# A change to a kernel

A Trainium2 kernel in raw Bass. Each change is traced through the code before it is run; then its result is given, and at the end why.

## The inputs

From the reference program:

~~~python
kernel_name = 'mk_macaron_d2_jaxref_r8_13ceb9'
~~~

The reference program's inputs, by name, type and shape:

~~~text
L0_attn_x: float32 [8, 256, 128]
L0_attn_w_qkv: float32 [384, 128]
L0_attn_b_qkv: float32 [384]
L0_attn_w_lepe: float32 [128, 1, 3]
L0_attn_b_lepe: float32 [128]
L0_ffn_router_w: float32 [64, 128]
L0_ffn_w_gate: float32 [64, 128, 96]
L0_ffn_w_up: float32 [64, 128, 96]
L0_ffn_w_down: float32 [64, 96, 128]
L0_ffn_ws_gate_up: float32 [128, 192]
L0_ffn_ws_down: float32 [96, 128]
L1_attn_Wq: float32 [128, 1024]
L1_attn_bq: float32 [1024]
L1_attn_Wk: float32 [128, 1024]
L1_attn_Wv: float32 [128, 1024]
L1_attn_Wproj: float32 [1024, 128]
L1_attn_bproj: float32 [128]
L1_attn_Wr: float32 [128, 160]
L1_attn_br: float32 [160]
L1_attn_b_nd: float32 [10, 128]
L1_ffn_Wg: float32 [128, 8]
L1_ffn_bg: float32 [8]
L1_ffn_W1: float32 [8, 128, 512]
L1_ffn_b1: float32 [8, 512]
L1_ffn_W2: float32 [8, 512, 128]
L1_ffn_b2: float32 [8, 128]
~~~

## The kernel

This version passes the check below. Parts that the changes do not touch are left out, as marked.

~~~python
from contextlib import ExitStack
import numpy as np
import concourse.bass as bass
from concourse import mybir
F32 = mybir.dt.float32
BF16 = mybir.dt.bfloat16
F16 = mybir.dt.float16
I32 = mybir.dt.int32
F32R = mybir.dt.float32r
ALU = mybir.AluOpType
ACT = mybir.ActivationFunctionType
AX = mybir.AxisListType
ds = bass.ds
P = 128
BATCH = 8
SEQ = 256
TOKENS = BATCH * SEQ
# ... lines 18 to 24 left out
CH = H1 // 2
# ... lines 26 to 29 left out
    def __init__(self, sem, start=0):
        self.sem, self.n = sem, start
# ... lines 32 to 35 left out
class Core:
    def __init__(self, nc, ctx):
        self.nc, self.ctx, self.sem_ctx = nc, ctx, ctx
        self.stage_sems = []
        self.indirect_sems = [ctx.enter_context(nc.semaphore(f"indirect{i}")) for i in range(12)]
# ... lines 41 to 43 left out
    def sem(self, name):
        s = self.sem_ctx.enter_context(self.nc.semaphore(name))
        self.stage_sems.append(s)
        return s
    def indirect(self, totals):
        own = [(self.indirect_sems[i], self.indirect_counts[i]) for i in range(len(totals))]
        for i, n in enumerate(totals):
            self.indirect_counts[i] += n
        return own
    def wait_input(self, eng, q):
        eng.wait_ge(self.input_loaded[q], 16)
class Front:
    K, ROW, REGION = 2, 132, TOKENS
# ... lines 57 to 61 left out
    PASSES = 2 * TOKENS // P + E1 - 1
    TILES_OUT = E1 * TOKENS // P + E1 - 1
    def __init__(self, core, name, ctx, w, fills):
        nc = core.nc
        sb = lambda n, s, d=F32: ctx.enter_context(nc.sbuf_tensor(f"{name}_{n}", s, d))
        sem = lambda n: core.sem(f"{name}_{n}")
        K, group = self.K, self.group
        self.core, self.w, self.fills = core, w, fills
# ... lines 70 to 91 left out
        self.both = sb("both", [P, TILES])
# ... lines 93 to 123 left out
    def number(self, pool, g):
        K, G = self.K, self.group
# ... lines 126 to 129 left out
    def scatter(self, pool, g):
        for k in range(self.K):
            for t in range(self.group):
                at = self.slot[:, k, self.group * g + t:self.group * g + t + 1]
                pool.indirect_dma_start(self.slots_dram[:, :], bass.IndirectOffsetOnAxis(ap=at, axis=0),
# ... lines 135 to 150 left out
        G, core = self.group, self.core
# ... lines 152 to 236 left out
    def double(self, act, g):
        act.wait_ge(self.xn_ready, self.group * (g + 1))
        act.activation(self.rows[:, g, 1, :, 0:P], self.rows[:, g, 0, :, 0:P], ACT.Copy).then_inc(self.rows_doubled, 1)
class Early:
# ... lines 241 to 245 left out
        self.core = core
# ... lines 247 to 254 left out
    def place(self, ctx, w):
        sb = lambda n, s, d=F32: ctx.enter_context(self.core.nc.sbuf_tensor(f"early_{n}", s, d))
        self.w = w
        self.wq, self.wk, self.wv = ([sb(f"{n}_{part}", [P, H1 * D1]) for part in ("high", "rest")]
                                     for n in ("wq", "wk", "wv"))
        self.wr = [sb(f"wr_{part}", [P, 2, 2, 64]) for part in ("high", "rest")]
        self.wp = sb("wp", [P, CH, P])
        self.bq = sb("bq", [P, 2, CH])
# ... lines 263 to 295 left out
    def sync(self, sp):
# ... lines 297 to 300 left out
        sp.dma_start(self.wp[:, :, :], w["Wproj"].rearrange("(c p) n -> p c n", p=P)).then_inc(self.loaded, 16)
# ... lines 302 to 309 left out
    def scalar(self, act):
        act.wait_ge(self.loaded, self.LOADS * 16)
        act.wait_ge(self.zeroed, 4)
        for raw, parts in self.cuts:
            high_part(lambda out, in_: act.activation(out, in_, ACT.Copy), parts[0], raw).then_inc(self.w_high, 1)
# ... lines 315 to 323 left out
        self.core = core
# ... lines 325 to 362 left out
        for i, last in ((0, 0), (1, P - 1)):
# ... lines 364 to 418 left out
    sem, before = sent
# ... lines 420 to 424 left out
    core.x = ctx.enter_context(nc.sbuf_tensor("x", [P, TILES, P], F32))
    core.ident = ctx.enter_context(nc.sbuf_tensor("ident", [P, P], F32))
    core.identb = ctx.enter_context(nc.sbuf_tensor("identb", [P, P], BF16))
    core.tri = ctx.enter_context(nc.sbuf_tensor("tri", [P, P], BF16))
    core.before = ctx.enter_context(nc.sbuf_tensor("before", [P, P], BF16))
    core.ones = ctx.enter_context(nc.sbuf_tensor("ones", [P, P], BF16))
    core.psum = ctx.enter_context(nc.psum_tensor("psum", [P, 8, 512], F32))
    core.bank = [core.psum[:, i, :] for i in range(8)]
    core.const_filled = core.sem("const_filled")
    core.const_ready = core.sem("const_ready")
# ... lines 435 to 448 left out
class LayerNorm:
    def __init__(self, core, ctx, name, xn=None, padded=False):
        nc = core.nc
        self.core, self.padded = core, padded
        sb = lambda n, s, d=F32: ctx.enter_context(nc.sbuf_tensor(f"{name}_{n}", s, d))
        self.xn = sb("xn", [P, TILES, P]) if xn is None else xn
        self.xnT = sb("xnT", [P, BATCH, SEQ + 2] if padded else [P, TOKENS])
# ... lines 456 to 507 left out
    def take_quarter(self, act, q):
        act.wait_ge(self.turned, q + 1)
        if self.padded:
            act.activation(self.xnT[:, 2 * q:2 * q + 2, 1:SEQ + 1], self.ps[q].rearrange("p (b n) -> p b n", n=SEQ),
                           ACT.Copy).then_inc(self.xnT_ready, 1)
        else:
            act.activation(self.xnT[:, 512 * q:512 * q + 512], self.ps[q][:, :], ACT.Copy).then_inc(self.xnT_ready, 1)
# ... lines 515 to 523 left out
class QuarterNorm(LayerNorm):
    def __init__(self, core, ctx, name, banks, padded=False):
        super().__init__(core, ctx, name, padded=padded)
        nc = core.nc
        sb = lambda n: ctx.enter_context(nc.sbuf_tensor(f"{name}_{n}", [P, TILES], F32))
# ... lines 529 to 538 left out
    def moments_of(self, dve, first, end):
        own = slice(first, end)
# ... lines 541 to 543 left out
        dve.tensor_scalar(self.ve[:, own], self.mean_var[:, own, 1], EPS, None, ALU.add).then_inc(self.var_ready, 1)
    def roots(self, dve, first, end, n):
        own = slice(first, end)
        rstd, t, ve = self.rstd[:, own], self.newton[:, own], self.ve[:, own]
        self.guess(dve, first, end, n)
        for _ in range(3):
# ... lines 550 to 552 left out
    def guess(self, dve, first, end, n):
        own = slice(first, end)
        half, rstd = self.newton[:, own].bitcast(I32), self.rstd[:, own].bitcast(I32)
        dve.wait_ge(self.var_ready, n)
        self.step(dve, dve.tensor_scalar(half, self.ve[:, own].bitcast(I32), 1, None, ALU.logical_shift_right))
        self.step(dve, dve.tensor_scalar(rstd, half, -1.0, float(0x5F3759DF), ALU.mult, ALU.add))
    def refine(self, pool, step, first, end):
        own = slice(first, end)
        rstd, t, ve = self.rstd[:, own], self.newton[:, own], self.ve[:, own]
        for _ in range(3):
# ... lines 563 to 566 left out
    def shifts(self, dve, first, end):
        own = slice(first, end)
        dve.scalar_tensor_tensor(self.shift[:, own], self.mean_var[:, own, 0], -1.0, self.rstd[:, own], ALU.mult,
# ... lines 570 to 584 left out
def mixture_one(core, name, ctx, w):
    nc = core.nc
    sb = lambda n, s, d=F32: ctx.enter_context(nc.sbuf_tensor(f"{name}_{n}", s, d))
    bank = core.bank
    K = Front.K
    SLOTS = P
    PASSES, ROW = Front.PASSES, Front.ROW
    FIRST = -(-(K * TOKENS // 2 - E1 * (SLOTS - 1)) // SLOTS)
    YBUF = 10
    WBUF = 3
    GROUPS = ((0, 1), (1, 2), (2, 4), (4, FIRST), (FIRST, FIRST + 1), (FIRST + 1, FIRST + 3), (FIRST + 3, FIRST + 6),
              (FIRST + 6, FIRST + 12), (FIRST + 12, FIRST + 20), (FIRST + 20, PASSES))
# ... lines 597 to 631 left out
    sem = lambda n: core.sem(f"{name}_{n}")
# ... lines 633 to 657 left out
    def sync(sp):
# ... lines 659 to 670 left out
        def read(first, end, numbers):
            for g, (a, b) in enumerate(GROUPS):
                for i in range(max(a, first), min(b, end)):
                    at = numbers[i - first] if i - first < len(numbers) else number(i)
                    sp.dma_start(xin[:, i:i + 1, :], regions[:, ds(at, 1), :]).then_inc(x_loaded[g], 16)
        sp.wait_ge(at_ready, 1)
        numbers = [number(i) for i in range(FIRST)]
        wait_sent(sp, first_sent, Front.HALF_SENT)
        read(0, FIRST, numbers)
        sp.wait_ge(at_ready, 2)
        numbers = [number(i) for i in range(FIRST, FIRST + EARLY)]
        wait_sent(sp, second_sent, Front.HALF_SENT)
        read(FIRST, PASSES, numbers)
# ... lines 684 to 719 left out
    def tensor(pe):
# ... lines 721 to 744 left out
        def warm():
            for _ in range(WARM):
                pe.matmul(bank[3], core.ones[:, :], some, start=True, stop=True)
        warm()
        def turn(i):
            g = next(g for g, (_, end) in enumerate(GROUPS) if i < end)
# ... lines 751 to 775 left out
        for i in range(PASSES):
            last_of_wave = i + 1 in (FIRST, PASSES)
# ... lines 778 to 780 left out
            if i not in (0, FIRST):
# ... lines 782 to 787 left out
    def scalar(act):
        def take(g):
# ... lines 790 to 792 left out
            act.activation(fr.xnT[:, :], bank[g], ACT.Copy).then_inc(fr.xnT_ready, 1)
# ... lines 794 to 815 left out
        for q in (2, 3):
            act.wait_ge(back_loaded[q], 16)
            for k in range(K):
                for t in range(4 * q, 4 * q + 4):
                    act.activation(back[:, t, k, :], back[:, t, k, :], ACT.Copy,
                                   scale=weight[:, k, t:t + 1]).then_inc(back_scaled, 1)
    def vector(dve):
# ... lines 823 to 835 left out
        def places_in_list(first, n):
            own = slice(first, first + n)
            step(dve.tensor_tensor(tile_cmp[:, own, :], bcast(tile_number[:, 0:n], E1),
                                   end_tile[:, :].unsqueeze(1).to_broadcast([P, n, E1]), ALU.is_ge))
            dve.tensor_reduce(tile_sum[:, own], tile_cmp[:, own, :], AX.X, ALU.add)
            step(dve.tensor_tensor(tile_pick[:, own, :], tile_cmp[:, own, :],
                                   gap[:, :].unsqueeze(1).to_broadcast([P, n, E1]), ALU.mult))
            step(dve.tensor_reduce(tile_skip[:, own], tile_pick[:, own, :], AX.X, ALU.add))
        def whole_tiles():
# ... lines 845 to 851 left out
            places_in_list(0, FIRST)
            dve.tensor_copy(tile_expert[:, 0:FIRST], tile_sum[0:1, 0:FIRST]).then_inc(experts_ready, 1)
            dve.tensor_tensor(tile_at[:, 0:FIRST], tile_skip[0:1, 0:FIRST], tile_number[0:1, 0:FIRST],
                              ALU.add).then_inc(at_ready, 1)
            step(dve.tensor_scalar(first_tile[:, :], first_tile[:, :], -1.0, float(FIRST), ALU.mult, ALU.add))
            step(dve.scalar_tensor_tensor(taken[:, 0:E1], first_tile[:, :], 0.0, tiles_of[:, :], ALU.max, ALU.min))
        def other_tiles():
            n, own = PASSES - FIRST, slice(FIRST, PASSES)
# ... lines 860 to 867 left out
            places_in_list(FIRST, n)
            step(dve.tensor_scalar(tile_sum[:, own], tile_sum[:, own], float(E1 - 1), None, ALU.min))
            dve.tensor_copy(tile_expert[:, own], tile_sum[0:1, own]).then_inc(experts_ready, 1)
            dve.scalar_tensor_tensor(tile_at[:, own], tile_skip[0:1, own], taken[0:1, 0:1], tile_number[0:1, 0:n],
# ... lines 872 to 911 left out
        for i in range(PASSES):
            last_of_wave = i + 1 in (FIRST, PASSES)
            if not last_of_wave:
                xT_out(i + 1)
            if i not in (0, FIRST):
# ... lines 917 to 956 left out
def mixture_zero(core, name, ctx, w):
    nc = core.nc
    sb = lambda n, s, d=F32: ctx.enter_context(nc.sbuf_tensor(f"{name}_{n}", s, d))
    ln = LayerNorm(core, ctx, name)
    bank = core.bank
    PAIRS = E0 // 2
    WP = 4
# ... lines 964 to 1000 left out
    WIDTH = 5
# ... lines 1002 to 1005 left out
    PASSES = TILES // PASS
    own_token = sb("own_token", [P, PASSES + 1, PAIRS])
    APART = WP * WIDTH + WIDTH
    of_slot = sb("of_slot", [P, PAIRS, WIDTH])
    S16 = sb("S", [P, RING, BLOCK], F16)
    S = S16[:, :, :].bitcast(BF16)
# ... lines 1012 to 1028 left out
    sem = lambda n: core.sem(f"{name}_{n}")
# ... lines 1030 to 1126 left out
    def tensor(pe):
# ... lines 1128 to 1179 left out
        for half in range(2):
# ... lines 1181 to 1189 left out
            with pe.Fori(0, n) as t:
                for k in range(HALF):
# ... lines 1192 to 1197 left out
                    for j in range(WP):
                        at = WP * APART * k + WP * WIDTH * j
                        out = bank[4][:, at:at + WP * WIDTH].rearrange("p (q i) -> p q i", i=WIDTH)
# ... lines 1201 to 1205 left out
        def gate_up(q):
# ... lines 1207 to 1211 left out
            for j in range(2):
                for i in range(2):
                    at = P * (2 * q + j) + CAPACITY * i
                    last = pe.matmul(gate_up_bank(q)[CAPACITY * i:CAPACITY * i + CAPACITY, j, :],
                                     XT[:, at:at + CAPACITY], wgu[s][:, 2 * j + i, :], start=True, stop=True)
# ... lines 1217 to 1226 left out
        def down(q):
# ... lines 1228 to 1234 left out
            for j in range(2):
                for i in range(2):
                    at = P * (2 * (q % 2) + j)
                    last = pe.matmul(y_bank(g)[CAPACITY * i:CAPACITY * i + CAPACITY, at:at + P],
# ... lines 1239 to 1248 left out
        for r in range(ROUNDS + 2):
# ... lines 1250 to 1255 left out
            if r in SHARED_AT:
                shared_out(SHARED_AT.index(r))
# ... lines 1258 to 1263 left out
        with pe.Fori(0, passes) as t:
# ... lines 1265 to 1280 left out
            for i, (b, tiles) in enumerate(BACK):
                pe.wait_ge(sums_ready, t * len(BACK) + (i + 1))
                for k in range(tiles.start, tiles.stop):
                    at = P * (k - tiles.start)
                    last = pe.transpose(bank[b][:, at:at + P], sums[:, P * k:P * k + P], core.ident[:, :])
                last.then_inc(sums_turned, 1)
    def scalar(act):
        def copy(out, in_):
            return act.activation(out, in_, ACT.Copy)
        ln.deviation(act)
        for q in range(4):
            act.wait_ge(ln.xn_ready, 4 * (q + 1))
            act.activation(xpart[:, 0, 4 * q:4 * q + 4, :], ln.xn[:, 4 * q:4 * q + 4, :], ACT.Copy,
                           scale=RAISED_X).then_inc(x_high, 1)
            ln.take_quarter(act, q)
        for h in range(2):
# ... lines 1297 to 1303 left out
            act.activation(halves_of(tiles, 0), in_pair(ex[:, tiles, :]), ACT.Copy, scale=RAISED_W).then_inc(w_high, 1)
# ... lines 1305 to 1311 left out
        def take_chunk(k):
            act.wait_ge(gathered, k + 1)
            act.activation(XT[:, BLOCK * k:BLOCK * k + BLOCK].rearrange("p (j n) -> p n j", j=WP),
                           chunk_bank[k].rearrange("p (n j) -> p n j", j=WP), ACT.Copy,
# ... lines 1316 to 1337 left out
        with act.Fori(0, passes) as t:
            for i, (_, tiles) in enumerate(BACK):
# ... lines 1340 to 1343 left out
                own = slice(P * tiles.start, P * tiles.stop)
                g = tiles.start // 4
                copy(sums[:, own], sum_bank[g][:, own.start - BLOCK * g:own.stop - BLOCK * g]).then_inc(sums_ready, 1)
    def vector(dve):
# ... lines 1348 to 1438 left out
        for i in range(2):
            own = slice(CAPACITY * i, CAPACITY * i + CAPACITY)
            last = dve.tensor_scalar(wslot[own, :], wboth[own, :, i], 1.0 / RAISED_W, None, ALU.mult)
# ... lines 1442 to 1468 left out
        for r in range(ROUNDS + 2):
# ... lines 1470 to 1477 left out
            if r in SHARED_AT:
                shared_add(SHARED_AT.index(r))
# ... lines 1480 to 1484 left out
        with dve.Fori(0, passes) as t:
# ... lines 1486 to 1490 left out
            for i, (b, tiles) in enumerate(BACK):
                dve.wait_ge(sums_turned, t * len(BACK) + (i + 1))
                for k in range(tiles.start, tiles.stop):
                    at = P * (k - tiles.start)
                    xt = core.x[:, :, :].rearrange("p (t i) n -> p t i n", i=PASS)[:, ds(t, 1), k, :]
                    dve.scalar_tensor_tensor(xt.rearrange("p t n -> p (t n)"), bank[b][:, at:at + P],
# ... lines 1497 to 1503 left out
def attention_zero(core, name, ctx, w):
    nc = core.nc
    sb = lambda n, s, d=F32: ctx.enter_context(nc.sbuf_tensor(f"{name}_{n}", s, d))
    sem = lambda n: core.sem(f"{name}_{n}")
    bank = core.bank
# ... lines 1509 to 1513 left out
    STEPS = H0 // 2
    GROUPS = H0 // HG
    LEAD = 3
# ... lines 1517 to 1525 left out
    turned = [[sb(f"turned{i}{a}", [P, GROUPS, SEQ]) for a in range(2)] for i in range(NT)]
# ... lines 1527 to 1529 left out
    shift = [sb(f"shift{i}", [P, SEQ], BF16) for i in range(2)]
    PT = [sb(f"PT{i}", [P, 2, 2, SEQ]) for i in range(4)]
    OT = [sb(f"OT{i}", [P, SEQ]) for i in range(2)]
# ... lines 1533 to 1563 left out
    FIRST, END = -STEPS - LEAD, BATCH * STEPS + 4
# ... lines 1565 to 1573 left out
    def place(n):
        return n // STEPS, n % STEPS
    def units(n):
        i, u = place(n + LEAD)
        return [(i + 1, 2 * u + j) for j in range(2)] if 0 <= i + 1 < BATCH else [None, None]
    PAIRED = range(-STEPS, 0)
    def query_bank(b, h):
        n = (b * H0 + h) // 2 - STEPS - LEAD
        return bank[(3, 5)[h % 2]] if n in PAIRED and n % 2 == 0 else bank[h % 2]
    def group_of(n, lag):
        return (n - lag) // 2 if (n - lag) % 2 == 0 and 0 <= (n - lag) // 2 < BATCH * GROUPS else None
    def inside(b):
        return 0 <= b < BATCH
    def value_step(n):
        i, u = place(n)
        return i + 1 if u == 5 and 1 < i + 1 < BATCH else None
    def turned_at(n):
        i, u = place(n)
        if n in SECOND_AT:
            return 1, SECOND_AT.index(n)
        return (i + 2, u - 1) if 1 <= u <= 4 and 2 <= i + 2 < BATCH else None
# ... lines 1595 to 1607 left out
    def stacks(eng, b, step, heads):
# ... lines 1609 to 1612 left out
        for a, m in enumerate((q, k)):
            for copy in range(2):
                at = D0 * copy * (1, 2)[a]
                last = high_part(eng.tensor_copy, merge(m[:, :, :, at:at + D0]), merge(full[a]))
        step(last)
        for a, m in enumerate((q, k)):
            at = 2 * D0 if a == 0 else D0
            last = rest_part(eng, merge(m[:, :, :, at:at + D0]), merge(full[a]), merge(m[:, :, :, 0:D0]))
        return last
    EVERY, EIGHT, OTHERS = slice(0, H0), slice(0, H0 // 2), slice(H0 // 2, H0)
    def gpsimd(pool):
# ... lines 1624 to 1626 left out
        pool.memset(ln.xnT[:, :, 0:SEQ + 2:SEQ + 1], 0.0).then_inc(filled, 1)
# ... lines 1628 to 1633 left out
        for b in range(1, BATCH):
# ... lines 1635 to 1648 left out
    def tensor(pe):
# ... lines 1650 to 1665 left out
        def turn_stack(b, v):
# ... lines 1667 to 1674 left out
            for g in range(2):
                first = HG * (2 * (v // 2) + g)
                for t in range(2):
                    last = pe.transpose(bank[i][:, SEQ * g + P * t:SEQ * g + P * t + P],
# ... lines 1679 to 1682 left out
        def values_and_convolution(b):
# ... lines 1684 to 1689 left out
            for t in range(2):
                at = 1 + P * t
                pe.matmul(out[:, :, t, :], ln.xnT[:, b, at:at + P], wv[:, 0:2, :], start=True, stop=False,
                          skip_group_check=True)
                for j, by in ((2, -1), (3, 1)):
                    pe.matmul(out[:, 1, t, :], ln.xnT[:, b, at + by:at + by + P], wv[:, j, :], start=False, stop=False,
# ... lines 1696 to 1702 left out
        def scores_by_query(b, h):
# ... lines 1704 to 1709 left out
            for t in range(2):
                last = pe.matmul(bank[h % 2][:, SEQ * t:SEQ * t + SEQ], q[rows, g, P * t:P * t + P].bitcast(F32R),
                                 k[rows, g, :].bitcast(F32R), start=True, stop=True)
            last.then_inc(s1_done, 1)
        def scores_by_query_paired(b, h):
# ... lines 1715 to 1719 left out
            for t in range(2):
                for i in (h, h + 1):
                    rows = slice(HW * (i % HG), HW * (i % HG) + PARTS)
                    last = pe.matmul(query_bank(b, i)[:, SEQ * t:SEQ * t + SEQ],
# ... lines 1724 to 1735 left out
        def scores_by_key(b, u):
            m = b * STEPS + u
# ... lines 1738 to 1742 left out
            for t in range(2):
                for j in range(2):
                    h = 2 * u + j
                    rows = slice(HW * (h % HG), HW * (h % HG) + PARTS)
                    pe.matmul(bank[2 + 2 * (u % 2) + j][:, SEQ * t:SEQ * t + SEQ],
                              k[rows, h // HG, P * t:P * t + P].bitcast(F32R), q[rows, h // HG, :].bitcast(F32R),
                              start=True, stop=False, skip_group_check=True)
                for j in range(2):
                    h = 2 * u + j
                    rows = slice(HW * (h % HG), HW * (h % HG) + HW)
                    last = pe.matmul(bank[2 + 2 * (u % 2) + j][:, SEQ * t:SEQ * t + SEQ], select[rows, h, :],
                                     shift[b % 2][rows, :], start=False, stop=True, skip_group_check=True)
            last.then_inc(s2_done, 1)
        def values(m):
# ... lines 1757 to 1766 left out
            for t in range(2):
                for j in range(HG):
                    last = pe.matmul(bank[VB][VW * j:VW * j + VW, 0:SEQ], Vs[b % NT][:, t, HG * g + j, :],
                                     PT[(2 * m + j // 2) % 4][:, j % 2, t, :], start=(t == 0), stop=(t == 1))
            last.then_inc(pv_done, 1)
        def turn_out(m):
            pe.wait_ge(o_copied, m + 1)
            for t in range(2):
                last = pe.transpose(bank[VB][:, SEQ + P * t:SEQ + P * t + P], OT[m % 2][:, P * t:P * t + P],
# ... lines 1776 to 1783 left out
        for _ in range(10):
            pe.matmul(bank[3], core.ones[:, :], some, start=True, stop=True)
        ln.turn_quarter(pe, 0)
        for _ in range(2):
# ... lines 1788 to 1795 left out
        for n in range(FIRST, END):
            i, u = place(n)
            due = units(n)
            if 0 <= n < BATCH * STEPS:
# ... lines 1800 to 1822 left out
            if u == 7 and 4 <= i + 4 < BATCH:
# ... lines 1824 to 1829 left out
            if n in (-10, -8):
                project((-10, -8).index(n) + 2)
            if turned_at(n) and n < 0:
                turn_stack(*turned_at(n))
            if n in (5, 8):
                turn_tokens((5, 8).index(n) + 2)
    def scalar(act):
        def copy(out, in_):
            return act.activation(out, in_, ACT.Copy)
# ... lines 1839 to 1847 left out
        def take_stack(b, v):
            i = stack_bank(b, v)
            act.wait_ge(tk_done, 4 * b + v + 1)
            if b >= NT:
                act.wait_ge(s2_done, STEPS * (b - NT + 1))
            first = 2 * (v // 2)
            copy(turned[b % NT][v % 2][:, first:first + 2, :].bitcast(F32R),
                 bank[i].rearrange("p (g n) -> p g n", n=SEQ)).then_inc(tk_ready, 1)
        def take_values(b):
# ... lines 1857 to 1859 left out
            copy(Vs[b % NT][:, :, :, 0:D0].rearrange("p t h d -> p (t h) d"),
                 bank[value_bank(b)][:, 0:SEQ].rearrange("p (n d) -> p n d", d=D0)).then_inc(vs_ready, 1)
        def probabilities(b, u):
            m = b * STEPS + u
# ... lines 1864 to 1883 left out
        for n in range(FIRST, END):
            i, u = place(n)
            if 0 <= n < BATCH * STEPS:
# ... lines 1887 to 1891 left out
            if n in (5, 8):
                ln.take_quarter(act, (5, 8).index(n) + 2)
            if u == 7 and 4 <= i + 4 < BATCH:
                exponentials(i + 4)
    def vector(dve):
# ... lines 1897 to 1907 left out
        def maximum(b, h):
# ... lines 1909 to 1912 left out
            dve.tensor_reduce(negmax[:, :, h], query_bank(b, h).rearrange("p (t n) -> p t n", n=SEQ), AX.X, ALU.max,
# ... lines 1914 to 1923 left out
        def take_shift(b):
            dve.wait_ge(parts_turned, b + 1)
            if b >= 2:
                dve.wait_ge(s2_done, STEPS * (b - 1))
            dve.tensor_copy(shift[b % 2][:, :], bank[T].bitcast(BF16)[:, 0:SEQ]).then_inc(shift_ready, 1)
        def add_convolution(b):
            dve.wait_ge(vs_ready, b + 1)
            xb = core.x[:, 2 * b:2 * b + 2, :]
            dve.tensor_tensor(xb, xb, bank[value_bank(b)][:, SEQ:2 * SEQ].rearrange("p (t n) -> p t n", n=P),
                              ALU.add).then_inc(l_added, 1)
        def take_out(m):
# ... lines 1935 to 1937 left out
            dve.tensor_copy(OT[m % 2][:, :], bank[VB][:, 0:SEQ]).then_inc(o_copied, 1)
        def finish(m):
# ... lines 1940 to 1943 left out
            o = bank[VB][:, SEQ:2 * SEQ].rearrange("p (t j v) -> p t j v", t=2, v=VW)
# ... lines 1945 to 1961 left out
        dve.wait_ge(elu_ready, 1)
        step(rope(dve, 0, step, EVERY))
        stacks(dve, 0, step, EIGHT).then_inc(stacked, 1)
        stacks(dve, 0, step, OTHERS).then_inc(others_stacked, 1)
        elus(1)
        for n in range(FIRST, END):
            i, u = place(n)
            due = units(n)
            if n in (-10, -9):
                add_convolution((-10, -9).index(n))
            if n in (0, 1):
                ln.statistics_of(dve, 8 + 4 * n, 12 + 4 * n)
            if n == 2:
                ln.moments_of(dve, 8, TILES)
                ln.guess(dve, 8, TILES, 3)
                dve.sem_inc(guessed, 1)
            if u == 5 and inside(i + 1):
                split_maxima(i + 1)
            if value_step(n - 1) is not None:
                add_convolution(value_step(n - 1))
            if u == 7 and inside(i + 1):
                take_shift(i + 1)
            if due[0]:
                maximum(*due[0])
            if n in (-6, 0):
                elus((-6, 0).index(n) + 2)
            if u == 0 and 4 <= i + 3 < BATCH:
                elus(i + 3)
            if group_of(n, 4) is not None:
                finish(group_of(n, 4))
            if group_of(n, 3) is not None:
                take_out(group_of(n, 3))
            if due[1]:
                maximum(*due[1])
    return dict(sync=sync, gpsimd=gpsimd, tensor=tensor, scalar=scalar, vector=vector)
def attention_one(core, name, ctx, w):
    nc = core.nc
    sb = lambda n, s, d=F32: ctx.enter_context(nc.sbuf_tensor(f"{name}_{n}", s, d))
    ln = LayerNorm(core, ctx, name)
    bank = core.bank
    RSCALE = float(D1) ** -0.5
    GH, GROWS = Early.GH, Early.GROWS
    RROWS = 64 + GROWS
    POOL_NORMALISES = False
    PIECE_BANKS = (5, 6, 7, 4)
    early = core.early
    wq, wk, wv, wr, wp, bq, br, bp_row, bnd, z = (early.wq, early.wk, early.wv, early.wr, early.wp, early.bq, early.br,
                                                  early.bp_row, early.bnd, early.z)
    xs = [sb(f"xs_{part}", [P, 2, SEQ]) for part in ("high", "rest")]
    RT = sb("RT", [P, 2, SEQ])
    G = sb("G", [P, 2, H1, SPAN])
    X0 = [sb(f"X0_{i}", [P, H1, SPAN]) for i in range(2)]
    X1 = [sb(f"X1_{i}", [P, H1, 2 * SPAN]) for i in range(2)]
    Q = [sb(f"Q{i}", [P, CH, SEQ]) for i in range(2)]
    KT = [sb(f"KT{i}", [P, CH, SEQ]) for i in range(2)]
    V = [sb(f"V{i}", [P, 2, H1 * D1]) for i in range(2)]
    SLOTS = 4
    VLAG = 3
    TSLOTS = 2 * VLAG
    L = sb("L", [P, SLOTS, 3 * P])
    least = sb("least", [P, SLOTS, 2])
    pr = sb("pr", [P, SLOTS, 3 * P])
    sums = sb("sums", [P, SLOTS, 2])
    rinv = sb("rinv", [P, SLOTS, 2])
    PT = sb("PT", [P, TSLOTS, 3 * P])
    AT = ln.xn[:, :, :].rearrange("p a n -> p (a n)").rearrange("p (c n) -> p c n", n=SEQ)
    zeroed = core.sem(f"{name}_zeroed")
    x_biased = core.sem(f"{name}_x_biased")
    xs_high = core.sem(f"{name}_xs_high")
    xs_ready = core.sem(f"{name}_xs_ready")
    piece_done = core.sem(f"{name}_piece_done")
    piece_read = [core.sem(f"{name}_piece_read{i}") for i in range(len(PIECE_BANKS))]
    z_written = [core.sem(f"{name}_z_written{c}") for c in range(2)]
    x_turned = [[core.sem(f"{name}_x_turned{i}{c}") for c in range(2)] for i in range(2)]
    s_done = core.sem(f"{name}_s_done")
    l_ready = core.sem(f"{name}_l_ready")
    p_ready = core.sem(f"{name}_p_ready")
    inv_ready = core.sem(f"{name}_inv_ready")
    pn_ready = core.sem(f"{name}_pn_ready")
    p_turned = core.sem(f"{name}_p_turned")
# ... lines 2042 to 2061 stand in the diff
    def wait_piece(eng, b, *kind):
        _, i, n = at(b, kind)
        eng.wait_ge(piece_read[i], n + 1)
    def by_act(kind):
# ... lines 2066 to 2072 stand in the diff
            for c in range(2):
                heads = slice(RH * c, RH * c + RH)
                for q in range(2):
                    wait_piece(sp, b, "G", 4 * c + 2 * q)
                    wait_piece(sp, b, "G", 4 * c + 2 * q + 1)
                    rows = z[s][q].ap().rearrange("(p h n) -> p h n", h=H1, n=ZW)
                    sp.dma_start(rows[:, heads, SPAN:2 * SPAN], G[:, q, heads, :]).then_inc(z_written[c], 16)
                sp.wait_ge(z_written[c], 32 * (b + 1))
                if b == 0 and c == 0:
                    core.early.wait_pads(sp)
                if b >= 2:
                    sp.wait_ge(l_ready, H1 * (b - 2) + RH * (c + 1))
                for q in range(2):
                    turned = bass.AP(z[s][q], RH * c * ZW + 2 * SPAN - 1 - SPAN * q,
                                     [[H1 * ZW - 1, P], [ZW, RH], [1, SPAN * (q + 1)]])
                    sp.dma_start((X0, X1)[q][s][:, heads, :], turned).then_inc(x_turned[s][c], 16)
    def gpsimd(pool):
        pool.memset(RT[:, :, :], 0.0).then_inc(zeroed, 1)
        def split(b):
            if b >= 2:
                pool.wait_ge(piece_done, at(b - 1, ("R", 0))[0])
            pool.wait_ge(ln.xnT_ready, b // 2 + 1)
            full, high, rest = ln.xnT[:, SEQ * b:SEQ * b + SEQ], xs[0][:, b % 2, :], xs[1][:, b % 2, :]
            high_part(pool.tensor_copy, high, full).then_inc(xs_high, 1)
            pool.wait_ge(xs_high, b + 1)
            rest_part(pool, rest, full, high).then_inc(xs_ready, 1)
        def add_bias(b):
            xb = core.x[:, 2 * b:2 * b + 2, :]
            pool.wait_ge(ln.xn_ready, 4 * (b // 2 + 1))
            pool.tensor_tensor(xb, xb, bp_row[:, :].unsqueeze(1).to_broadcast([P, 2, P]), ALU.add).then_inc(x_biased, 1)
        pool.wait_ge(ln.xn_ready, 4)
        ln.normalise(pool, 1)
        split(0)
        split(1)
        ln.normalise(pool, 2)
        ln.normalise(pool, 3)
        pool.wait_ge(early.prepared, 1)
        add_bias(0)
        add_bias(1)
        for b in range(BATCH):
            if POOL_NORMALISES:
                for h in range(H1):
                    normalise(pool, b, h)
            if b + 2 < BATCH:
                split(b + 2)
                add_bias(b + 2)
    def normalise(eng, b, h):
        n = b * H1 + h
        o = n % SLOTS
        eng.wait_ge(inv_ready, n + 1)
        eng.tensor_scalar(pr[:, o, 0:P], pr[:, o, 0:P], rinv[:, o, 0:1], None, ALU.mult)
        eng.tensor_scalar(pr[:, o, P:3 * P], pr[:, o, P:3 * P], rinv[:, o, 1:2], None, ALU.mult).then_inc(pn_ready, 1)
    def tensor(pe):
        ln.turn_quarter(pe, 0)
        early.wait_split(pe)
        def piece(b, kind):
            which, j = kind
            s = b % 2
            _, i, used = at(b, kind)
            out = bank[PIECE_BANKS[i]]
            if which == "R":
                pe.wait_ge(xs_ready, b + 1)
            if kind == ("G", 0):
                wait_piece(pe, b, "R", 0)
            if used:
                pe.wait_ge(piece_read[i], used)
            if which == "R":
                for c in range(2):
                    last = matmul_by_parts(pe, out[0:RROWS, SEQ * c:SEQ * c + SEQ],
                                           [m[:, c, :, :].rearrange("p g n -> p (g n)")[:, 0:RROWS] for m in wr],
                                           [m[:, s, :] for m in xs], True, True)
            elif which == "G":
                c, q, g = j // 4, (j % 4) // 2, j % 2
                rows = slice(64 * g, 64 * g + GROWS)
                last = pe.matmul(out, RT[rows, c, P * q:P * q + P],
                                 bnd[rows, :, :].rearrange("p h n -> p (h n)"), start=True, stop=True)
            elif which == "QK":
                for a, m in enumerate((wq, wk)):
                    last = matmul_by_parts(pe, out[:, SEQ * a:SEQ * a + SEQ], [i[:, P * j:P * j + P] for i in m],
                                           [i[:, s, :] for i in xs], True, True)
            else:
                t, half = j // 2, j % 2
                last = matmul_by_parts(pe, out, [m[:, s, P * t:P * t + P] for m in xs],
                                       [m[:, 512 * half:512 * half + 512] for m in wv], True, True)
            last.then_inc(piece_done, 1)
        def tables(b, u):
            pair = [k for k in STEPS[u] if k[0] == "G"]
            if pair:
                for _, i, used in (at(b, k) for k in pair):
                    pe.wait_ge(piece_read[i], used)
                for k in pair:
                    piece(b, k)
        def projections(b, u):
            for k in STEPS[u]:
                if k[0] != "G":
                    piece(b, k)
        def scores(b, c):
            s, n = b % 2, b * H1 + 2 * c
            wait_piece(pe, b, "QK", c)
            if not n:
                pe.wait_ge(ln.xnT_ready, 4)
            if n:
                pe.wait_ge(l_ready, n)
            for keys, queries in ((slice(0, P), slice(0, P)), (slice(0, 2 * P), slice(P, 2 * P))):
                for i in range(2):
                    rows = slice(D1 * i, D1 * i + D1)
                    out = bank[i][:, 0:P] if keys.stop == P else bank[i][:, P:3 * P]
                    last = pe.matmul(out, Q[s][rows, c, queries], KT[s][rows, c, keys], start=True, stop=True)
                    if keys.stop > P:
                        last.then_inc(s_done, 1)
        def turn(b, c):
            for i in range(2):
                n = b * H1 + 2 * c + i
                pe.wait_ge(pn_ready, n + 1)
                if n >= 2:
                    pe.wait_ge(pT_ready, n - 1)
                for j in range(3):
                    last = pe.transpose(bank[2 + i][:, P * j:P * j + P], pr[:, n % SLOTS, P * j:P * j + P],
                                        core.ident[:, :])
                last.then_inc(p_turned, 1)
        def values(b, c):
            s, m = b % 2, b * CH + c
            pe.wait_ge(pT_ready, 2 * m + 2)
# ... lines 2196 to 2209 stand in the diff
                    last = pe.matmul(o[D1 * i:D1 * i + D1, queries], V[s][:, kt, D1 * h:D1 * h + D1],
                                     PT[:, (2 * m + i) % TSLOTS, keys], start=(kt == 0), stop=(kt == 1),
                                     skip_group_check=True)
# ... lines 2213 to 2223 stand in the diff
            if n in (5, 8, 12):
                ln.turn_quarter(pe, (5, 8, 12).index(n) + 1)
        for n in range(BATCH * CH + VLAG):
            b, u = n // CH, n % CH
            if b < BATCH:
                scores(b, u)
            if b + 1 < BATCH:
                tables(b + 1, u)
            if 0 <= n - VLAG:
                values((n - VLAG) // CH, (n - VLAG) % CH)
            if b + 1 < BATCH:
                projections(b + 1, u)
            if u == VLAG and b:
                project(b - 1)
            if 0 <= n - 1 < BATCH * CH:
                turn((n - 1) // CH, (n - 1) % CH)
        project(BATCH - 1)
    def store_piece(eng, is_act, b, kind):
        which, j = kind
        s = b % 2
        g, i, _ = at(b, kind)
        out = bank[PIECE_BANKS[i]]
        copy = (lambda dst, src: eng.activation(dst, src, ACT.Copy)) if is_act else eng.tensor_copy
        eng.wait_ge(piece_done, g + 1)
        if which == "R":
            for c in range(2):
                last = eng.tensor_scalar(RT[0:RROWS, c, :], out[0:RROWS, SEQ * c:SEQ * c + SEQ], br[0:RROWS, c:c + 1],
                                         -1.0, ALU.add, ALU.mult)
        elif which == "G":
            c, q, half = j // 4, (j % 4) // 2, j % 2
            if b:
                eng.wait_ge(z_written[c], 32 * b)
            first = RH * c + GH * half
            last = copy(G[:, q, first:first + GH, :], out.rearrange("p (h n) -> p h n", n=SPAN))
        elif which == "QK":
            if is_act:
                eng.activation(Q[s][:, j, :], out[:, 0:SEQ], ACT.Identity, bias=bq[:, 1, j:j + 1], scale=-RSCALE)
            else:
                eng.tensor_scalar(Q[s][:, j, :], out[:, 0:SEQ], bq[:, 0, j:j + 1], -RSCALE, ALU.add, ALU.mult)
            last = copy(KT[s][:, j, :], out[:, SEQ:2 * SEQ])
        else:
            t, half = j // 2, j % 2
            last = copy(V[s][:, t, 512 * half:512 * half + 512], out)
        last.then_inc(piece_read[i], 1)
    def pieces_stored(eng, is_act, b, u):
        for k in STEPS[u]:
            if by_act(k) == is_act:
                store_piece(eng, is_act, b, k)
    def scalar(act):
        ln.deviation(act)
        ln.take_quarter(act, 0)
        def probabilities(n):
            o = n % SLOTS
            act.wait_ge(l_ready, n + 1)
            if n >= SLOTS:
                act.wait_ge(p_turned, n - SLOTS + 1)
            act.activation(pr[:, o, 0:P], L[:, o, 0:P], ACT.Exp, bias=least[:, o, 0:1], scale=-1.0,
                           accum_out=sums[:, o, 0:1])
            act.activation(pr[:, o, P:3 * P], L[:, o, P:3 * P], ACT.Exp, bias=least[:, o, 1:2], scale=-1.0,
                           accum_out=sums[:, o, 1:2]).then_inc(p_ready, 1)
        def take_turned(n):
            act.wait_ge(p_turned, n + 1)
            if n >= TSLOTS:
                act.wait_ge(pv_done, (n - TSLOTS) // 2 + 1)
            act.activation(PT[:, n % TSLOTS, :], bank[2 + n % 2][:, 0:3 * P], ACT.Copy).then_inc(pT_ready, 1)
        def take_values(m):
# ... lines 2290 to 2297 stand in the diff
            if n in (6, 10, 14):
                ln.take_quarter(act, (6, 10, 14).index(n) + 1)
        for n in range(BATCH * CH + VLAG):
            b, u = n // CH, n % CH
            if 2 <= n < BATCH * CH + 2:
                for i in range(2):
                    take_turned(2 * (n - 2) + i)
            if b < BATCH:
                for i in range(2):
                    probabilities(2 * n + i)
            if b + 1 < BATCH:
                pieces_stored(act, True, b + 1, u)
            if 0 <= n - VLAG:
                take_values(n - VLAG)
    def vector(dve):
        ln.statistics(dve)
        ln.normalise(dve, 0)
        def logits(b, h):
            s, n = b % 2, b * H1 + h
            o = n % SLOTS
            dve.wait_ge(s_done, n + 1)
            if n >= SLOTS:
                dve.wait_ge(p_ready, n - SLOTS + 1)
            if h % RH == 0:
                dve.wait_ge(x_turned[s][h // RH], 32 * (b // 2 + 1))
            S = bank[h % 2]
            dve.tensor_tensor_reduce(L[:, o, 0:P], S[:, 0:P], X0[s][:, h, :], 1.0, 3.0e38, ALU.add, ALU.min,
                                     least[:, o, 0:1])
            dve.tensor_tensor_reduce(L[:, o, P:3 * P], S[:, P:3 * P], X1[s][:, h, :], 1.0, 3.0e38, ALU.add, ALU.min,
                                     least[:, o, 1:2]).then_inc(l_ready, 1)
        def invert(b, h):
            n = b * H1 + h
            dve.wait_ge(p_ready, n + 1)
            if POOL_NORMALISES and n >= SLOTS:
                dve.wait_ge(pn_ready, n - SLOTS + 1)
            dve.reciprocal(rinv[:, n % SLOTS, :], sums[:, n % SLOTS, :]).then_inc(inv_ready, 1)
# ... lines 2334 to 2343 stand in the diff
        for n in range(BATCH * CH):
            b, u = n // CH, n % CH
            if u == VLAG + 1 and b:
                add(b - 1)
            for i in range(2):
                logits(b, 2 * u + i)
            if b + 1 < BATCH:
                pieces_stored(dve, False, b + 1, u)
            for i in range(2):
                invert(b, 2 * u + i)
        add(BATCH - 1)
    return dict(sync=sync, gpsimd=gpsimd, tensor=tensor, scalar=scalar, vector=vector)
def build(nc, w, out, stages):
    with ExitStack() as ctx:
        core = Core(nc, ctx)
        core.out_rows = out.rearrange("(t p) d -> p t d", p=P)
        make_constants = constants(core)
        stage_done = core.sem("stage_done")
        fills = Fills(core, ("f1", "g1"))
        core.fills = {name: OneFill(fills, i) for i, name in enumerate(("f1", "g1"))}
        core.early = Early(core)
        core.ahead = Ahead(core)
        held_ahead = ctx.enter_context(ExitStack())
        core.ahead.place(held_ahead, w)
        made, sems, held = [], [], []
        for name, make in stages:
            if len(held) >= 2:
                held[-2].close()
            held.append(ctx.enter_context(ExitStack()))
            if name == "f1":
                core.early.place(ctx, w)
            with ExitStack() as local:
                core.ctx, core.sem_ctx, core.stage_sems = local, held[-1], []
                if name == "f1":
                    core.early.place_raw(local)
                made.append(make(core, name, local, w))
                sems.append(core.stage_sems)
                if name == "a0":
                    fills.place(core, local)
                    core.early.place_pad(local)
            if name == "a0":
                held_ahead.close()
        block = ctx.enter_context(nc.Block())
        x_dram = w["x"].rearrange("(t p) d -> p t d", p=P)
        names = [name for name, _ in stages]
        def stage_end(eng, n):
            eng.drain().then_inc(stage_done, 1)
            eng.wait_ge(stage_done, 5 * (n + 1))
        @block.sync
        def _(sp):
            for q in range(4):
                sp.dma_start(core.x[:, 4 * q:4 * q + 4, :], x_dram[:, 4 * q:4 * q + 4, :]).then_inc(core.input_loaded[q], 16)
            for n, st in enumerate(made):
                st["sync"](sp)
                if names[n] == "a0":
                    fills.sync(sp)
                    core.early.write_pads(sp)
                if n:
                    for s in sems[n - 1]:
                        sp.sem_clear(s)
                stage_end(sp, n)
            sp.wait_ge(core.stored, 4 * 16)
        @block.gpsimd
        def _(pool):
            make_constants(pool)
            for n, st in enumerate(made):
                if names[n] == "a0":
                    fills.gpsimd(pool)
                    core.early.fill_pad(pool)
                st["gpsimd"](pool)
                stage_end(pool, n)
        @block.tensor
        def _(pe):
            pe.wait_ge(core.const_ready, 5)
            for n, st in enumerate(made):
                st["tensor"](pe)
                stage_end(pe, n)
        @block.scalar
        def _(act):
            for n, st in enumerate(made):
# ... lines 2424 to 2426 left out
        def _(dve):
# ... lines 2428 to 2434 left out
def rotary_tables():
    position = np.arange(SEQ, dtype=np.float32)[:, None]
    step = np.exp(np.arange(0, D0, 2, dtype=np.float32) * np.float32(-np.log(10000.0) / D0))
# ... lines 2438 to 2443 left out
def kernel(**inputs):
# ... lines 2445 to 2449 left out
    laid = {
# ... lines 2451 to 2461 left out
        "bq": i[a + "bq"].reshape(CH, P).T, "br": i[a + "br"].reshape(2, RH * NB1).T, "bproj": i[a + "bproj"],
# ... lines 2463 to 2472 left out
    return r.results[0]["out"].reshape(BATCH, SEQ, P)
~~~

## The check

Each version is built for the chip and then run in the instruction-level simulator with its race detector on. The run must end, and the outputs must be finite and agree with the reference within bounds. A version can fail by a data race, a semaphore race, a deadlock, NaN or inf, wrong values, a read of memory that it has not written, or a refusal by the build. The simulator fills memory that was never written with NaN and refuses most reads of bytes that still belong to an earlier tile. The race detector takes semaphore waits and drains, with what follows from them, as order. Queue order serves between TensorE's matmuls and transposes, except in the row-tile case below; on another engine it does not order a compute instruction's write after an earlier compute instruction's read, whatever the distance. It also counts as data races, when nothing orders them, two engines on one PSUM bank and 32-partition quadrant, reads included; two matmuls from different row tiles of one tiling mode into one bank and quadrant; and two Pool instructions in which different Q7 cores both read or both write the same 16 partitions, the cores being counted from each operand's start partition. A wait on an engine's compute instruction covers its earlier compute instructions. Most reads of SBUF or PSUM bytes last written under another tensor's name are refused, padding included.

## Change 1, to the kernel above

~~~diff
--- before.py
+++ after.py
@@ -2042,20 +2042,21 @@
     pT_ready = core.sem(f"{name}_pT_ready")
     pv_done = core.sem(f"{name}_pv_done")
     aT_ready = core.sem(f"{name}_aT_ready")
-    out_done = core.sem(f"{name}_out_done")
-    out_added = core.sem(f"{name}_out_added")
     STEPS = ([("R", 0), ("QK", 0)], [("G", 0), ("G", 1), ("QK", 1)], [("G", 2), ("G", 3), ("QK", 2)],
              [("G", 4), ("G", 5), ("QK", 3)], [("G", 6), ("G", 7), ("QK", 4)],
              [("QK", 5), ("V", 0)], [("QK", 6), ("V", 1), ("V", 2)], [("QK", 7), ("V", 3)])
     FIRST = ([("R", 0)] + [("G", j) for j in range(4)] + [("QK", 0), ("QK", 1)] + [("G", j) for j in range(4, 8)]
              + [("QK", 2), ("V", 0), ("V", 1), ("V", 2), ("V", 3)] + [("QK", j) for j in range(3, 8)])
     pieces, in_bank = {}, [0] * len(PIECE_BANKS)
-    for b in range(BATCH):
-        for k in FIRST if b == 0 else [k for step in STEPS for k in step]:
-            n = len(pieces)
-            i = n % (len(PIECE_BANKS) if b == 0 else 2)
-            pieces[b, k] = n, i, in_bank[i]
-            in_bank[i] += 1
+    def in_step(n):
+        b, u = n // CH, n % CH
+        own = [(b + 1, k) for k in STEPS[u]] if b + 1 < BATCH else []
+        return own + ([(b - 1, ("O", 0))] if u == VLAG and b else [])
+    for k in [(0, k) for k in FIRST] + [k for n in range(BATCH * CH) for k in in_step(n)] + [(BATCH - 1, ("O", 0))]:
+        n = len(pieces)
+        i = n % (len(PIECE_BANKS) if n < len(FIRST) else 3)
+        pieces[k] = n, i, in_bank[i]
+        in_bank[i] += 1
     first_reads = [len(range(i, len(FIRST), len(PIECE_BANKS))) for i in range(len(PIECE_BANKS))]
     def at(b, kind):
         return pieces[b, kind]
@@ -2066,7 +2067,7 @@
         which, j = kind
         if POOL_NORMALISES:
             return which == "V"
-        return which != "R" and j % 2 == 1
+        return which not in "RO" and j % 2 == 1
     def sync(sp):
         for b in range(BATCH):
             s = b % 2
@@ -2196,14 +2197,12 @@
             if c == 0:
                 for j in range(4):
                     wait_piece(pe, b, "V", j)
-            if m >= 2:
-                pe.wait_ge(aT_ready, m - 1)
+            if m:
+                pe.wait_ge(aT_ready, m)
             else:
-                i = PIECE_BANKS.index(4 + 3 * m)
+                i = PIECE_BANKS.index(4)
                 pe.wait_ge(piece_read[i], first_reads[i])
-            if c == 1 and b:
-                pe.wait_ge(out_added, b)
-            o = bank[4 + 3 * (c % 2)]
+            o = bank[4]
             for kt, keys, queries in ((0, slice(0, SEQ), slice(0, SEQ)), (1, slice(SEQ, 3 * P), slice(P, SEQ))):
                 for i in range(2):
                     h = 2 * c + i
@@ -2213,11 +2212,14 @@
             last.then_inc(pv_done, 1)
         def project(b):
             pe.wait_ge(aT_ready, CH * (b + 1))
+            _, i, used = at(b, ("O", 0))
+            pe.wait_ge(piece_read[i], used)
+            out = bank[PIECE_BANKS[i]]
             for q in range(2):
                 for c in range(CH):
-                    last = pe.matmul(bank[7][:, P * q:P * q + P], AT[:, c, P * q:P * q + P], wp[:, c, :],
+                    last = pe.matmul(out[:, P * q:P * q + P], AT[:, c, P * q:P * q + P], wp[:, c, :],
                                      start=(c == 0), stop=(c == CH - 1))
-            last.then_inc(out_done, 1)
+            last.then_inc(piece_done, 1)
         pe.wait_ge(zeroed, 1)
         for n, k in enumerate(FIRST):
             piece(0, k)
@@ -2290,8 +2292,8 @@
             b, c = m // CH, m % CH
             act.wait_ge(pv_done, m + 1)
             if b:
-                act.wait_ge(out_done, b)
-            act.activation(AT[:, c, :], bank[4 + 3 * (c % 2)][:, 0:SEQ], ACT.Copy).then_inc(aT_ready, 1)
+                act.wait_ge(piece_done, at(b - 1, ("O", 0))[0] + 1)
+            act.activation(AT[:, c, :], bank[4][:, 0:SEQ], ACT.Copy).then_inc(aT_ready, 1)
         for n, k in enumerate(FIRST):
             if by_act(k):
                 store_piece(act, True, 0, k)
@@ -2334,10 +2336,12 @@
             if not POOL_NORMALISES:
                 normalise(dve, b, h)
         def add(b):
-            dve.wait_ge(out_done, b + 1)
+            n, i, _ = at(b, ("O", 0))
+            dve.wait_ge(piece_done, n + 1)
             dve.wait_ge(x_biased, b + 1)
             xb = core.x[:, 2 * b:2 * b + 2, :]
-            dve.tensor_tensor(xb, xb, bank[7][:, 0:SEQ].rearrange("p (t n) -> p t n", n=P), ALU.add).then_inc(out_added, 1)
+            dve.tensor_tensor(xb, xb, bank[PIECE_BANKS[i]][:, 0:SEQ].rearrange("p (t n) -> p t n", n=P),
+                              ALU.add).then_inc(piece_read[i], 1)
         for k in FIRST:
             if not by_act(k):
                 store_piece(dve, False, 0, k)
~~~

### Trace

1. Diff in order.
 - Semaphores `out_done` and `out_added` go.
 - The `pieces` table is built from `in_step`. It now holds a piece `("O", 0)` per batch. The first 21 pieces rotate over 4 banks, later ones over 3 (5, 6, 7).
 - `by_act` excludes "O".
 - `values` uses bank 4 only, and waits for `aT_ready >= m`.
 - `project` writes a piece bank, waits for `piece_read`, and increments `piece_done`.
 - `take_values` waits on `piece_done` and reads bank 4.
 - `add` waits on `piece_done`, reads the piece bank and increments `piece_read[i]`.

2. Table construction. STEPS has 8 entries, one per unit of a batch, with 2+3+3+3+3+2+3+2 = 21 pieces. FIRST has 1+4+2+4+1+4+5 = 21. The keys are `(b, kind)` tuples, which `pieces[b, kind]` looks up. `VLAG = 3` and `STEPS` are defined above `in_step`. First phase by bank: i=0 gets n=0,4,...,20 (6 pieces); i=1, 2 and 3 get 5 each. `first_reads` still gives [6,5,5,5]. The next piece, n=21, has i=0 and used=6, so the counts carry over.

3. Does the table order equal the PE issue order, on which every `piece_done >= n+1` rests? PE in step n issues `tables` (G pieces), `values`, `projections` (the others), then `project(b - 1)` if `u == VLAG and b`. Each STEPS entry lists its G pieces before the rest, and `in_step` appends O(b-1) under the same condition.
 - Step 11 (b=1, u=3): G4, G5, QK3 of batch 2, then O(0), on both sides.
 - Step 59 (b=7, u=3): `own` is empty, O(6) only.
 - Steps 64 to 66 have u = 0..2, so no project; `project(BATCH - 1)` comes last, as does (7, O).
 The orders agree. Matmuls complete in program order, so the count names its piece.

4. O(0) with numbers. Batch 1 takes n=21..41. Batch 2 starts at n=42 with R; then QK0 43, G0 44, G1 45, QK1 46, G2 47, G3 48, QK2 49, G4 50, G5 51, QK3 52, O(0) 53. 53%3=2, bank 7. Its predecessor in that bank is n=50, G4. `pe.wait_ge(piece_read[i], used)` waits for its read. The next piece in the bank is n=56: step 12 holds G6 54, G7 55, QK4 56. QK4 runs `pe.wait_ge(piece_read[i], used)`, whose used includes O(0), so DVE's `add` read comes before the overwrite. No two-engine access to bank 7 is left unordered.

5. Can that wait close a cycle? PE in step 12 stops at QK4 until DVE's `add(0)`, which opens DVE step 12. `add` needs O(0), which PE issued in step 11, and `x_biased >= 1`, which Pool supplies before its loop. O(0) needs G4 read: DVE stores it in step 11 after logits, whose scores PE issued at the start of step 11. The store's `z_written` wait concerns the preceding batch's G copies, whose reads lie in earlier steps. O(0) also needs `aT_ready >= 8`: ACT's `take_values(7)` at step 10. G6 and G7 need n=51 and n=52, both stored by ACT in step 11 ahead of its `take_values(8)`. No cycle forms.

6. Does the tighter `aT_ready >= m` stop? At PE step n, `values` has m = n-3 and needs `take_values(m-1)`, in ACT step n-1. That step needs turns from PE step n-2, scores and pieces from PE step n-1, and `pv_done` from PE step n-1. The batch's first take is the delicate one: `take_values(8)` waits for O(0) done, and PE issues O(0) in step 11 after `values` of m=8 but before `values` of m=9 in step 12. Its wait is therefore met. The last, m=63 in step 66, needs take 62 in ACT step 65; the wait there is for O(6), issued in step 59.

7. Bank 4. m=0 waits for `piece_read[3] >= 5`; its pieces are n=3,7,11,15,19, so all five are read. After n=20 nothing has i=3. For m≥1, `aT_ready >= m` covers the ACT read of m-1. The two heads write partitions 0–63 and 64–127, separate quadrants, so neither `start` clears the other's bits. The kt=1 write falls in columns started by kt=0.

8. AT reuse. `take_values` for batch b overwrites AT[:, c] only after `piece_done >= n+1` of O(b-1), whose last matmul finishes after every earlier read of AT. For b=0 no wait is needed or was removed. In `project`, q=1's `start` clears the bank's bits once q=0's sum is complete; the Trainium skill's PSUM page says it clears bits, not data.

9. Is `piece_read[i]` now a semaphore race, since ACT and DVE both increment it? Each bank's next piece is issued only after `piece_read[i] >= used`, and its reader waits for that piece. The increments are therefore a chain, each ordered after the one before. `add` contributes one increment where the table counts one. O never reaches `store_piece`, since STEPS and FIRST do not contain it. `by_act`: "QK" and "G" are not substrings of "RO", so their parity rule stands.

10. Other projections with three banks. Step u=0: R and QK0 follow V2 and QK7 of the earlier steps. u=1: G0 takes V3's bank, G1 takes R's, QK1 takes QK0's; all are read in steps before. u=6: QK6, V1, V2 follow QK4, QK5, V0. u=7: QK7, V3 follow QK6, V1. Each predecessor is stored in an earlier step. After an O at u=3, the step u=4 case was step 5. Row tiles of G pieces in one bank are separated by the read wait.

11. Pool's `split(b)` waits for `piece_done >= at(b - 1, ("R", 0))[0]`. For b=3 that is 42: pieces 0..41, which include all of batch 1 that read xs slot 1. For b=4 it is the index of R(3), and O(0) is counted in both table and semaphore, so slot 0's readers of batch 2 are done.

12. The removed waits: `out_added` protected bank 7 from `values`, which no longer uses that bank; `out_done` protected AT and the add, both replaced. `add` has one PSUM operand and one SBUF operand, legal on VectorE. The removed semaphores have no use left in the printed lines, and `piece_read` is still a stage semaphore, cleared later.

13. Weighing: the riskiest access is the `add` read of a rotating bank beside the later QK4 or other piece. It is closed by `pe.wait_ge(piece_read[i], used)` with the add's own `.then_inc(piece_read[i], 1)`. No fault was found; the version is expected to pass.

Verdict before the run: it passes the check (chance of passing: 92 in 100).

### Result

The version passed the check. It also gave the right result on a Trainium2 chip.

## Why change 1 passed

A near version failed with a data race:

~~~text
PsumBankConflict: PSUM bank conflict (core 0): PE WRITE(psum) and the earlier Activation READ(psum) both use PSUM bank 4, partitions 0-31, and nothing orders them: the earlier instruction is Activation instruction #509 and engine PE is only synchronized with Activation instructions through #506.
Prior Instruction I-11527 : ACT Activation wait:S[a1_pv_done]>=1 out=[dt.float32@a1_xn_set:[[2048, 128], [1, 256]]] in=[dt.float32@psum_set+2048:[[4096, 128], [1, 256]], 0, 1, 0] func=ActivationFunctionType.Copy  update:S[a1_aT_ready]++1
[cut]
~~~

From that version to this one (the hunks that bear on the fault; 4 others are left out):

~~~diff
--- before.py
+++ after.py
@@ -2051,15 +2049,16 @@
              + [("QK", 2), ("V", 0), ("V", 1), ("V", 2), ("V", 3)] + [("QK", j) for j in range(3, 8)])
     pieces, in_bank = {}, [0] * len(PIECE_BANKS)
-    for b in range(BATCH):
-        for k in FIRST if b == 0 else [k for step in STEPS for k in step]:
-            n = len(pieces)
-            i = n % (len(PIECE_BANKS) if b == 0 else 3)
-            pieces[b, k] = n, i, in_bank[i]
-            in_bank[i] += 1
+    def in_step(n):
+        b, u = n // CH, n % CH
+        own = [(b + 1, k) for k in STEPS[u]] if b + 1 < BATCH else []
+        return own + ([(b - 1, ("O", 0))] if u == VLAG and b else [])
+    for k in [(0, k) for k in FIRST] + [k for n in range(BATCH * CH) for k in in_step(n)] + [(BATCH - 1, ("O", 0))]:
+        n = len(pieces)
+        i = n % (len(PIECE_BANKS) if n < len(FIRST) else 3)
+        pieces[k] = n, i, in_bank[i]
+        in_bank[i] += 1
     first_reads = [len(range(i, len(FIRST), len(PIECE_BANKS))) for i in range(len(PIECE_BANKS))]
     def at(b, kind):
         return pieces[b, kind]
-    def values_out(c):
-        return bank[4][:, SEQ * (c % 2):SEQ * (c % 2) + SEQ]
     def wait_piece(eng, b, *kind):
         _, i, n = at(b, kind)
@@ -2199,12 +2198,10 @@
                 for j in range(4):
                     wait_piece(pe, b, "V", j)
-            if m >= 2:
-                pe.wait_ge(aT_ready, m - 1)
+            if m:
+                pe.wait_ge(aT_ready, m)
             else:
                 i = PIECE_BANKS.index(4)
                 pe.wait_ge(piece_read[i], first_reads[i])
-            if c == 1 and b:
-                pe.wait_ge(out_added, b)
-            o = values_out(c)
+            o = bank[4]
             for kt, keys, queries in ((0, slice(0, SEQ), slice(0, SEQ)), (1, slice(SEQ, 3 * P), slice(P, SEQ))):
                 for i in range(2):
@@ -2293,6 +2293,6 @@
             act.wait_ge(pv_done, m + 1)
             if b:
-                act.wait_ge(out_done, b)
-            act.activation(AT[:, c, :], values_out(c), ACT.Copy).then_inc(aT_ready, 1)
+                act.wait_ge(piece_done, at(b - 1, ("O", 0))[0] + 1)
+            act.activation(AT[:, c, :], bank[4][:, 0:SEQ], ACT.Copy).then_inc(aT_ready, 1)
         for n, k in enumerate(FIRST):
             if by_act(k):
~~~

The riskiest place is bank 4, into which every `values` now writes while ACT empties it in `take_values`. The passing text has `if m: pe.wait_ge(aT_ready, m)`, so the matmuls of product m start only after ACT's copy of product m-1 has finished. m=0 waits for `first_reads[3]` = 5 reads of the bank's pieces.

The near version put alternate products in the two halves of bank 4 through `values_out(c)`, but kept the two-buffer wait `pe.wait_ge(aT_ready, m - 1)` for m >= 2. There m=1 waits for `piece_read[i]` but not for `aT_ready`. The message names ACT's copy with `wait:S[a1_pv_done]>=1`, reading 256 columns from `psum_set+2048`, which is element 4*512, the start of bank 4. That is `take_values(0)`. The PE write is likely `values` of m=1, into the other half. Different columns do not help: the check and the Trainium skill's PSUM page both count a conflict by bank and 32-partition quadrant.

The kernel before the change could keep the looser wait because `bank[4 + 3 * (c % 2)]` used banks 4 and 7. The projection now rotates through banks 5, 6 and 7. `pe.wait_ge(piece_read[i], used)`, together with `add`'s `.then_inc(piece_read[i], 1)`, keeps the next piece off its bank.

The trace in hindsight. The forecast was right. Step 7 decided it: "For m≥1, `aT_ready >= m` covers the ACT read of m-1" is the wait that the near version lacked. Steps 4 and 9 closed the rotating bank of the projection. Step 10 is false for batch 1: "R and QK0 follow V2 and QK7" and "G0 takes V3's bank". Pieces 21, 22 and 23 follow n=20, 17 and 18, which are QK7, QK4 and QK5 of `FIRST`. Those are waited for through `used` all the same, so the conclusion stands. The numbers of steps 4 to 6 recount correctly (O(0) is 53, bank 7, next user 56). The pass settles the deadlock doubts of steps 5 and 6.

When double-buffered PSUM outputs are moved into one bank, check that the writer's wait covers the other engine's read of the immediately preceding output; disjoint column halves of a bank, on the same partitions, do not separate a TensorE write from a ScalarE read.
